# A change to a kernel

A Trainium2 kernel in raw Bass. Each change is traced through the code before it is run; then its result is given, and at the end why.

## The inputs

From the reference program:

~~~python
kernel_name = 'mk_rec_standalone_d1_rec_r8_8d88cc'
_drawn_inputs = setup_inputs
def setup_inputs(seed: int=0):
    np.random.seed(seed)
    _w = jnp.asarray
    def _rec_inputs():
        import jax
        import jax.numpy as jnp
        _rk = jax.random.key(seed)
        r_x = -0.000125008 + 0.999885 * jax.random.normal(jax.random.fold_in(_rk, 1), (2048, 32, 64), jnp.float32)
        return r_x
    r_x = _rec_inputs()
    def _L0_rec_setup():
        import jax, jax.numpy as jnp
        import numpy as np
        B, N_FEAT, D = (2048, 32, 64)
        HID1, HID2, HOF = (1024, 512, 64)
        OUT = 1
        N_PAIRS = N_FEAT * (N_FEAT - 1) // 2
        EPS = 1e-05
        def _batchnorm(h, g, beta):
            m = jnp.mean(h, axis=0)
            v = jnp.var(h, axis=0)
            return g * (h - m) * jax.lax.rsqrt(v + EPS) + beta
        _IU, _JU = np.triu_indices(N_FEAT, k=1)
        key = jax.random.key(seed)
        ks = jax.random.split(key, 16)
        s = 0.02
        return {'x': jax.random.normal(ks[0], (B, N_FEAT, D), dtype=jnp.float32), 'W1': jax.random.normal(ks[1], (N_FEAT * D, HID1), dtype=jnp.float32) * s, 'b1': jnp.zeros((HID1,), jnp.float32), 'g1': jnp.ones((HID1,), jnp.float32), 'beta1': jnp.zeros((HID1,), jnp.float32), 'W2': jax.random.normal(ks[2], (HID1, HID2), dtype=jnp.float32) * s, 'b2': jnp.zeros((HID2,), jnp.float32), 'g2': jnp.ones((HID2,), jnp.float32), 'beta2': jnp.zeros((HID2,), jnp.float32), 'W3': jax.random.normal(ks[3], (HID2, HOF), dtype=jnp.float32) * s, 'b3': jnp.zeros((HOF,), jnp.float32), 'Wc': jax.random.normal(ks[4], (HOF + N_PAIRS, OUT), dtype=jnp.float32) * s, 'bc': jnp.zeros((OUT,), jnp.float32)}
    _L0_rec_all = _L0_rec_setup()
    _L0_rec_in = {k: v for k, v in _L0_rec_all.items() if k in ('W1', 'b1', 'g1', 'beta1', 'W2', 'b2', 'g2', 'beta2', 'W3', 'b3', 'Wc', 'bc')}
    del _L0_rec_all
    return {'r_x': r_x, 'L0_rec_W1': _L0_rec_in['W1'], 'L0_rec_b1': _L0_rec_in['b1'], 'L0_rec_g1': _L0_rec_in['g1'], 'L0_rec_beta1': _L0_rec_in['beta1'], 'L0_rec_W2': _L0_rec_in['W2'], 'L0_rec_b2': _L0_rec_in['b2'], 'L0_rec_g2': _L0_rec_in['g2'], 'L0_rec_beta2': _L0_rec_in['beta2'], 'L0_rec_W3': _L0_rec_in['W3'], 'L0_rec_b3': _L0_rec_in['b3'], 'L0_rec_Wc': _L0_rec_in['Wc'], 'L0_rec_bc': _L0_rec_in['bc']}
def setup_inputs(seed=0):
    import zlib
    import numpy as np
    out = dict(_drawn_inputs(seed))
    spreads = {'L0_rec_b1': (0.0, 2.0),
     'L0_rec_g1': (1.0, 0.6),
     'L0_rec_beta1': (0.0, 2.0),
     'L0_rec_b2': (0.0, 2.0),
     'L0_rec_g2': (1.0, 0.6),
     'L0_rec_beta2': (0.0, 0.8),
     'L0_rec_b3': (0.0, 2.0)}
    factors = {'L0_rec_W1': 2.777, 'L0_rec_W2': 2.77, 'L0_rec_W3': 2.716}
    for name, (base, spread) in spreads.items():
        noise = np.random.default_rng([zlib.crc32(name.encode()), seed]).standard_normal(out[name].shape)
        drawn = base * np.exp(spread * noise) if base else spread * noise
        out[name] = jnp.asarray(drawn.astype(out[name].dtype))
    for name, factor in factors.items():
        out[name] = (out[name] * factor).astype(out[name].dtype)
    return out
~~~

## The kernel

This version passes the check below. Parts that the changes do not touch are left out, as marked.

~~~python
import concourse.bass as bass
from concourse import mybir
from contextlib import ExitStack
FP32 = mybir.dt.float32
FP32R = mybir.dt.float32r
ALU = mybir.AluOpType
ACT = mybir.ActivationFunctionType
AX = mybir.AxisListType
P = 128
B, NF, D = 2048, 32, 64
F = NF * D
H1, H2, HO = 1024, 512, 64
EPS = 1e-5
NT = 512
TILES = B // NT
KT = F // P
DK = P // NF
HALF = H1 // 2
MT = HALF // P
K2 = H1 // P
M2 = H2 // P
XT_SLOTS = 8
HL_SLOTS = 4
W_STAGE = 8
PROD = 2
BLKS = NT // 32
HB = NT // 2
# ... lines 28 to 52 stand in the diff
        def sb(name, shape, dt=FP32):
            return ctx.enter_context(nc.sbuf_tensor(name, shape, dt))
        def sem(name):
            return ctx.enter_context(nc.semaphore(name))
        def row(tiles):
            return tiles.rearrange("p n c -> p (n c)")
        w_hl = sb("w_hl", [P, KT, 2, HALF], FP32R)
        x_hl = sb("x_hl", [P, HL_SLOTS, 2, NT], FP32R)
        xT = sb("xT", [P, XT_SLOTS, NT])
        x_raw = sb("x_raw", [P, BLKS, NT])
        h1 = sb("h1", [P, K2, TILES, NT])
        sum_in = sb("sum_in", [P, TILES, NT])
        pair_prod = sb("pair_prod", [P, PROD, NT])
        h2 = x_raw[:, :, :].rearrange("p (m n) c -> p m n c", m=M2)
# ... lines 67 to 70 left out
        c_full = setup[:, 0, P:2 * P].rearrange("p (j e) -> p j e", e=DK)
        ones = sb("ones", [P, P])
        c_raw = sb("c_raw", [P, NF])
        row_is = sb("row_is", [P, NF])
        wc_pairs = sum_in[:, 0, 0:NC]
        c_rows_of = row(setup[:, 2:TILES, :]).rearrange("p (i j) -> p i j", j=NF)
        c_mask = sb("c_mask", [P, DK])
        c_hl = sb("c_hl", [P, 2, P], FP32R)
        NPAR = 3 * K2 + 3 * M2
        par_rows = setup[0:NPAR, 1, 0:P]
        par = sb("par", [P, NPAR])
        b1_c, g1_c, be1_c = (par[:, i * K2:(i + 1) * K2] for i in range(3))
        b2_c, g2_c, be2_c = (par[:, 3 * K2 + i * M2:3 * K2 + (i + 1) * M2] for i in range(3))
        w3 = xT[:, 0, 0:M2 * HO].rearrange("p (m h) -> p m h", m=M2)
# ... lines 85 to 90 stand in the diff
        bw = sb("bw", [P, M2])
        warm = sb("warm", [P, 1])
        k3 = sb("k3", [P, 1])
        kc = sb("kc", [P, 1])
        st1 = sb("st1", [P, K2, TILES, 6])
        st2 = sb("st2", [P, M2, TILES, 6])
        mv1 = sb("mv1", [P, K2, 2])
        mv2 = sb("mv2", [P, M2, 2])
        ve = sb("ve", [P, K2])
        sd = sb("sd", [P, K2])
        r0 = sb("r0", [P, K2])
        nt = sb("nt", [P, K2])
        a1 = sb("a1", [P, K2])
        c1 = sb("c1", [P, K2])
        b2f = sb("b2f", [P, M2])
        v2 = sb("v2", [P, M2])
        v2_wide = sb("v2_wide", [P, QUAD])
        s2 = sb("s2", [P, M2])
        bws = sb("bws", [P, M2])
        eps_c = sb("eps_c", [P, 1])
        ps = [ctx.enter_context(nc.psum_tensor(f"ps{i}", [P, NT], FP32)) for i in range(8)]
        ps_par = ps[7][:, 0:NPAR]
        ps_c = ps[6][:, 0:P]
        ps_sum = ps[6][:, :]
        ps_b2 = ps[7][:, 64:64 + M2]
# ... lines 116 to 121 stand in the diff
        w_loaded = [sem(f"w_loaded{k}") for k in range(KT)]
        w2_loaded = sem("w2_loaded")
        c_loaded = sem("c_loaded")
        c_rows = sem("c_rows")
        par_loaded = sem("par_loaded")
        l3_loaded = sem("l3_loaded")
        y_stored = sem("y_stored")
        pool_set = sem("pool_set")
        par_turned = sem("par_turned")
        par_ready = sem("par_ready")
        c_split = sem("c_split")
        c_built = sem("c_built")
        c_turned = sem("c_turned")
        x_plus = sem("x_plus")
        turned = sem("turned")
# ... lines 137 to 156 left out
        h_hi = sem("h_hi")
        h_lo = sem("h_lo")
        pe_steps2 = sem("pe_steps2")
        b2_done = sem("b2_done")
        b2_ready = sem("b2_ready")
        m2_done = sem("m2_done")
        h2_ready = sem("h2_ready")
        h2_added = sem("h2_added")
        v2_ready = sem("v2_ready")
        s2_ready = sem("s2_ready")
        s2_summed = sem("s2_summed")
        mv2_ready = sem("mv2_ready")
# ... lines 169 to 178 stand in the diff
        def turned_slot(many, k):
            if many and k >= XT_SLOTS:
                return h1[:, MT + (k - XT_SLOTS) // TILES, (k - XT_SLOTS) % TILES, :]
            return xT[:, k % XT_SLOTS, :]
        def w_stage(w, k):
            if w == 0:
                return h1[:, k // TILES, k % TILES, :]
            return h1[:, K2 - 1 - k % W_STAGE // TILES, k % TILES, :]
        def w1_rows(w, k):
            if w:
                return w1_v[k, :, :, (w - 1) * HALF:w * HALF]
            lo, hi = PARTS[PART_OF[k]]
            return W1[P * lo:P * hi, 0:HALF].rearrange("(a t e) n -> t a e n", t=hi - lo, e=DK)[k - lo]
        def load_part(eng, piece, quarters):
            lo, hi = PARTS[max(piece - 1, 0)]
            groups = HALVES[piece] if piece < 2 else slice(0, BLKS)
            wide = 32 * (hi - lo)
            for q in quarters:
                eng.dma_start(x_raw[32 * q:32 * q + 32, groups, 32 * lo:32 * hi],
                              x_v[0, :, groups, P * lo + q * wide:P * lo + (q + 1) * wide]).then_inc(x_part[piece], 16)
        def load_x(eng, n, quarters, done, cols=slice(0, NT)):
            for q in quarters:
                eng.dma_start(x_raw[32 * q:32 * q + 32, :, cols],
                              x_v[n, :, :, q * NT + cols.start:q * NT + cols.stop]).then_inc(done, 16)
        def reload_x(eng, v, n, quarters):
            eng.wait_ge(turned, v * KT)
            load_x(eng, n, quarters, x_loaded)
        block = ctx.enter_context(nc.Block())
        @block.sync
        def _(sp):
            def load_w1(w, k):
                if w and k >= W_STAGE:
# ... lines 211 to 223 stand in the diff
            for i, v in enumerate((b2, g2, beta2)):
                sp.dma_start(par_rows[3 * K2 + i * M2:3 * K2 + (i + 1) * M2, :],
                             v.rearrange("(m p) -> m p", p=P)).then_inc(par_loaded, 16)
            sp.wait_ge(w_hi, TILES)
            load_w1(1, 0)
# ... lines 229 to 240 stand in the diff
            reload_x(sp, V_B, 0, (0, 1))
            sp.wait_ge(w_hi, 2 * KT)
            sp.wait_ge(w_lo, 2 * KT)
            for k in range(KT):
                load_w1(2, k)
            with sp.Fori(1, TILES) as n:
                reload_x(sp, n + V_B, n, (0, 1))
            sp.wait_ge(turned, V_END * KT)
            sp.dma_start(w2_raw, W2.rearrange("(k p) n -> p k n", p=P)).then_inc(w2_loaded, 16)
            sp.wait_ge(x_lo, V_END * KT)
            sp.dma_start(w3, W3.rearrange("(m p) h -> p m h", p=P)).then_inc(l3_loaded, 16)
# ... lines 252 to 260 stand in the diff
            pool.memset(ident, 0.0).then_inc(pool_set, 1)
            pool.memset(eps_c[:, :], EPS).then_inc(pool_set, 1)
            pool.wait_ge(pool_set, 2)
            pool.affine_select(out=ident, in_=ident, compare_op=ALU.not_equal, fill=1.0, base=0,
                               pattern=[[-1, P]], channel_multiplier=1).then_inc(pool_set, 1)
            pool.affine_select(out=row_is[:, :], in_=ones[:, 0:NF], compare_op=ALU.is_ge, fill=0.0, base=0,
                               pattern=[[-DK, NF]], channel_multiplier=1).then_inc(pool_set, 1)
            pool.wait_ge(pool_set, 5)
            pool.affine_select(out=row_is[:, :], in_=row_is[:, :], compare_op=ALU.is_ge, fill=0.0, base=DK - 1,
                               pattern=[[DK, NF]], channel_multiplier=-1).then_inc(pool_set, 1)
            pool.memset(row(setup[:, 2:TILES, :]), 0.0).then_inc(pool_set, 1)
            pool.memset(c_raw[:, :], 0.0).then_inc(pool_set, 1)
            def lo_of_w1(w, k):
# ... lines 274 to 277 left out
                pool.tensor_tensor(w_hl[:, k, 1, :], w_stage(w, k),
                                   w_hl[:, k, 0, :].bitcast(FP32), ALU.subtract).then_inc(w_lo, 1)
            def x_plus_lo(v, k):
                pool.wait_ge(x_lo, v * KT + k + 1)
                pool.tensor_tensor(turned_slot(True, k), turned_slot(True, k),
                                   x_hl[:, k % HL_SLOTS, 1, :].bitcast(FP32), ALU.add).then_inc(x_plus, 1)
            for k in range(KT):
                lo_of_w1(0, k)
            for k in range(W_AHEAD):
# ... lines 287 to 290 left out
                x_plus_lo(1, k)
            with pool.Fori(2, TILES) as n:
                for k in range(KT):
                    x_plus_lo(n, k)
            for k in range(KT):
                lo_of_w1(2, k)
# ... lines 297 to 303 stand in the diff
                act.wait_ge(w_loaded[k], 16 * (w + 1))
                if w:
                    act.wait_ge(pe_steps, (W_FROM[w] - 1) * KT + k + 1)
                act.copy(w_hl[:, k, 0, :], w_stage(w, k)).then_inc(w_hi, 1)
            def hi_of_half(half, k, ready, done):
                act.wait_ge(ready, k + 1)
                act.copy(x_hl[:, k, 0, COLS[half]], turned_slot(True, k)[:, COLS[half]]).then_inc(done, 1)
            def hi_of_x(v, k, many):
                act.wait_ge(turned, v * KT + k + 1)
                act.wait_ge(pe_steps, v * KT + k - HL_SLOTS + 1)
                act.copy(x_hl[:, k % HL_SLOTS, 0, :], turned_slot(many, k)).then_inc(x_hi, 1)
            def relu1(s, v, n):
                if s:
                    act.wait_ge(prod_done, TILES * KT - LAG + 1)
                for m in range(MT):
# ... lines 319 to 322 left out
                    act.activation(h1[:, s * MT + m, n, :], ps[m][:, :], ACT.Relu,
                                   bias=b1_c[:, s * MT + m:s * MT + m + 1]).then_inc(h1_ready, 1)
# ... lines 325 to 327 left out
            def hi_of_w2(k):
# ... lines 329 to 331 left out
                act.activation(w_hl[:, k, 0, :], w2_raw[:, k, :], ACT.Copy, scale=a1[:, k:k + 1]).then_inc(w2_hi, 1)
            def hi_of_h1(n, k, first):
# ... lines 334 to 339 left out
                act.copy(w_hl[:, K2 + k, 0, :], h1[:, k, n, :]).then_inc(h_hi, 1)
            def relu2(n):
                for m in range(M2):
                    if m < M2 - 1:
                        act.wait_ge(m2_done, n * (M2 - 1) + m + 1)
                    else:
                        act.wait_ge(pe_steps2, (n + 1) * K2)
                    act.activation(h2[:, m, n, :], ps[m][:, :], ACT.Relu, bias=b2f[:, m:m + 1]).then_inc(h2_ready, 1)
            def tile1(s, v, n, n_next):
                many = s == 0
                for k in range(KT):
                    if k == HL_SLOTS - 1:
                        relu1(s, v, n - 1)
                    hi_of_x(v, k, many)
                    if k == TURNED_EARLY + 1 and n_next is not None:
                        reload_x(act, v + 1, n_next, (2, 3))
                    if n_next is None and k == TURNED_EARLY:
                        root(0)
# ... lines 358 to 376 stand in the diff
                    hi_of_w1(0, w)
                if k == X1_LEFT_AT:
                    act.wait_ge(turned, KT // 2)
                    load_x(act, 1, (2, 3), x_left, LEFT)
# ... lines 381 to 392 stand in the diff
                if k == HL_SLOTS - 1:
                    relu1(0, 1, 0)
                hi_of_x(1, k, True)
                if k and k + W_LEAD < KT:
                    hi_of_w1(1, k + W_LEAD)
                if k == TURNED_EARLY + 1:
# ... lines 399 to 401 left out
            for k in range(KT):
                if k == HL_SLOTS - 1:
                    relu1(0, V_B, TILES - 1)
                hi_of_w1(2, k)
# ... lines 406 to 418 left out
            for k in range(K2 // 2, K2):
                hi_of_w2(k)
            with act.Fori(1, TILES) as n:
                for k in range(K2):
                    if k == K2 - 1:
                        act.wait_ge(b2_ready, 1)
# ... lines 425 to 439 stand in the diff
                pe.matmul(acc, w_hi_ap, x_hi_ap, start=start, stop=False)
                pe.matmul(acc, w_hi_ap, x_lo_ap, start=False, stop=False)
                return pe.matmul(acc, w_lo_ap, x_hi_ap, start=False, stop=stop)
            def half_tile(cols, hi_ready, lo_ready, done, first, weights=None):
                for k in range(HALF_K):
                    pe.wait_ge(hi_ready, k + 1)
# ... lines 446 to 449 left out
                    for m in range(MT):
                        wc = slice(m * P, (m + 1) * P)
                        mm = three(ps[m][:, cols], w_hl[:, k, 0, wc], w_hl[:, k, 1, wc],
                                   x_hl[:, k, 0, cols], x_hl[:, k, 1, cols], first and k == 0, False)
                    mm.then_inc(done, 1)
            def tile1(v, pairs=None, weights=None, k_from=0, turn_constants=False):
                for k in range(k_from, KT):
                    hi, lo = x_hl[:, k % HL_SLOTS, 0, :], x_hl[:, k % HL_SLOTS, 1, :]
# ... lines 458 to 462 left out
                    for m in range(MT):
                        if k == 0:
                            pe.wait_ge(h1_ready, (v - 1) * MT + m + 1)
                        wc = slice(m * P, (m + 1) * P)
                        mm = three(ps[m][:, :], w_hl[:, k, 0, wc], w_hl[:, k, 1, wc], hi, lo, k == 0, k == KT - 1)
                        if k == KT - 1 and m < MT - 1:
                            mm.then_inc(m_done, 1)
                    if pairs is not None:
                        if not isinstance(pairs, int) or pairs or k >= 2:
                            pe.wait_ge(prod_done, pairs * KT + k - 1)
                        elif k == 0:
                            pe.wait_ge(c_split, 2)
                        pe.matmul(ps[4 + k % 2][:, :], c_hl[:, 0, :], hi, start=True, stop=False)
                        mm = pe.matmul(ps[4 + k % 2][:, :], c_hl[:, 1, :], hi, start=False, stop=True)
                    mm.then_inc(pe_steps, 1)
                    if turn_constants and k == PAR_AT:
# ... lines 479 to 485 stand in the diff
            for _ in range(WARM_UP):
                pe.matmul(ps[7][:, 0:P], ones[:, :], ones[:, :], start=True, stop=True)
            half_tile(COLS[0], x_hi_a, x_lo_a, pe_steps_a, True, weights=0)
            half_tile(COLS[1], x_hi, x_lo, pe_steps, False)
            tile1(0, weights=0, k_from=HALF_K, turn_constants=True)
            tile1(1, pairs=0, weights=1)
# ... lines 492 to 496 left out
            def step2(n, k, first, m_from=0, m_to=M2):
                pe.wait_ge(h_hi, n * K2 + k + 1)
                pe.wait_ge(h_lo, n * K2 + k + 1)
# ... lines 500 to 502 left out
                for m in range(m_from, m_to):
                    if k == 0:
                        if first:
                            pe.wait_ge(h1_ready, (2 * TILES - 1) * MT + m + 1)
                        else:
                            pe.wait_ge(h2_ready, (n - 1) * M2 + m + 1)
                    cols = slice(m * P, (m + 1) * P)
                    mm = three(ps[m][:, :], w_hl[:, k, 0, cols], w_hl[:, k, 1, cols],
                               w_hl[:, K2 + k, 0, :], w_hl[:, K2 + k, 1, :], k == 0, k == K2 - 1)
                    if k == K2 - 1 and (m < M2 - 1 or m_from):
                        mm.then_inc(m2_done, 1)
                    elif m == M2 - 1 and not m_from:
                        mm.then_inc(pe_steps2, 1)
            for k in range(K2):
                step2(0, k, True)
                if k == K2 - 2:
                    pe.wait_ge(c1w2_added, K2)
                    for m in range(M2):
                        mm = pe.matmul(ps_b2[:, m:m + 1], c1w2[:, m * P:(m + 1) * P], ones[:, 0:1],
                                       start=True, stop=True)
                    mm.then_inc(b2_done, 1)
# ... lines 524 to 536 stand in the diff
            mm.then_inc(y_done, 1)
            pe.wait_ge(s2_ready, 1)
# ... lines 539 to 545 stand in the diff
            def link(ins):
# ... lines 547 to 558 stand in the diff
                    where = table[:, (NF + 1) * i:(NF + 1) * (i + two)].rearrange("p (r c) -> p r c", r=two)[:, :, 1:1 + n]
                    mask = row_is[:, i:i + two].rearrange("p (r o) -> p r o", o=1).to_broadcast([P, two, n])
# ... lines 561 to 566 stand in the diff
                link(dve.tensor_reduce(c_raw[:, 1:NF], c_rows_of.rearrange("p i j -> p j i")[:, 1:NF, :], AX.X, ALU.add))
                for e in range(DK):
                    last = dve.tensor_scalar(c_full[:, :, e], c_raw[:, :], c_mask[:, e:e + 1], 0.5, ALU.mult, ALU.mult)
                last.then_inc(c_built, 1)
            def add_transpose_of_c():
# ... lines 572 to 577 stand in the diff
            def turn(v, k, many, reused=True, pairs_prev=None):
                if k == 0:
                    dve.wait_ge(x_loaded, v * 64)
                if not many and k >= XT_SLOTS:
                    dve.wait_ge(x_lo, v * KT + k - XT_SLOTS + 1)
                elif reused:
                    dve.wait_ge(x_lo, (v - 1) * KT + (k if many or pairs_prev is not None else k + XT_SLOTS) + 1)
                    if pairs_prev is not None:
                        dve.wait_ge(prod_done, pairs_prev * KT + k + 1)
                dve.transpose(turned_slot(many, k),
                              x_raw[:, :, :].rearrange("p b (i d) -> p b i d", d=D)[:, :, :, DK * k:DK * k + DK]
                              ).then_inc(turned, 1)
            def turn_first(k, half=None):
                part = PART_OF[k]
                lo, hi = PARTS[part]
                if k == lo:
                    dve.wait_ge(x_part[part + 1 if half is None else half], 64)
                g = slice(0, BLKS) if half is None else HALVES[half]
                cols = slice(0, NT) if half is None else COLS[half]
                dve.transpose(turned_slot(True, k)[:, cols],
                              x_raw[:, g, 32 * lo:32 * hi].rearrange("p b (a t e) -> p b a t e", t=hi - lo, e=DK)[:, :, :, k - lo, :]
                              ).then_inc(turned_a if half == 0 else turned, 1)
# ... lines 600 to 603 left out
            def lo_of_x(v, k, many, pairs=None, k_before=None):
# ... lines 605 to 607 left out
                dve.wait_ge(pe_steps, v * KT + k - HL_SLOTS + 1)
                dve.tensor_tensor(x_hl[:, k % HL_SLOTS, 1, :], turned_slot(many, k),
                                  x_hl[:, k % HL_SLOTS, 0, :].bitcast(FP32), ALU.subtract).then_inc(x_lo, 1)
            def product(v, n, pairs, k):
# ... lines 612 to 615 left out
                dst = ps_sum if k == 0 else pair_prod[:, k % PROD, :]
                dve.tensor_tensor(dst, ps[4 + k % 2][:, :], turned_slot(True, k), ALU.mult).then_inc(prod_done, 1)
            def add_up(n, pairs, k):
# ... lines 619 to 621 left out
                dve.tensor_tensor(ps_sum if k < KT - 1 else sum_in[:, n, :], ps_sum, pair_prod[:, k % PROD, :],
                                  ALU.add).then_inc(sum_done, 1)
            def stats1(s, v, n, m):
                dve.wait_ge(h1_ready, (v - 1) * MT + m + 1)
                dve.bn_stats(st1[:, s * MT + m, n, :], h1[:, s * MT + m, n, :]).then_inc(st1_done, 1)
            def first_tile():
                turn_first(0, 0)
                turn_first(1, 0)
                for k in range(HALF_K):
                    lo_of_half(0, k, x_hi_a, x_lo_a)
# ... lines 632 to 651 stand in the diff
                        lo_of_x(v, k, many, before[1], KT + k - LAG)
                        product(v - 1, *before, KT + k - LAG)
                    elif k >= LAG and now:
                        lo_of_x(v, k, many, now[1], k - LAG)
                        if k == LAG and before:
                            add_up(*before, KT - 1)
# ... lines 658 to 662 left out
                    for kk in (2 * k + 1, 2 * k + 2):
                        if kk < KT:
                            turn(v, kk, many, True, before and before[1])
                    if k == KT - 1 and not last:
                        turn(v + 1, 0, many_next, True, now and now[1])
# ... lines 668 to 671 left out
                    if stats and HL_SLOTS <= k < HL_SLOTS + MT:
                        stats1(stats[0], v, stats[1], k - HL_SLOTS)
# ... lines 674 to 680 left out
            def aggregate1(m):
                dve.wait_ge(st1_done, (m // MT + 1) * TILES * MT)
                link(dve.bn_aggr(mv1[:, m, :], st1[:, m, :, :].rearrange("p t s -> p (t s)")))
            def fold_scale(g, be, mv, a, c, lo, hi, batch):
                w = hi - lo
                dve.tensor_scalar(ve[:, 0:w], mv[:, lo:hi, 1], EPS, None, ALU.add).then_inc(ve_ready, 1)
                dve.wait_ge(sd_ready, batch + 1)
                link(dve.reciprocal(r0[:, 0:w], sd[:, 0:w]))
                link(dve.tensor_tensor(nt[:, 0:w], r0[:, 0:w], r0[:, 0:w], ALU.mult))
                link(dve.tensor_tensor(nt[:, 0:w], nt[:, 0:w], ve[:, 0:w], ALU.mult))
                link(dve.tensor_scalar(nt[:, 0:w], nt[:, 0:w], -0.5, 1.5, ALU.mult, ALU.add))
                link(dve.tensor_tensor(nt[:, 0:w], nt[:, 0:w], r0[:, 0:w], ALU.mult))
                link(dve.tensor_tensor(a[:, lo:hi], nt[:, 0:w], g[:, lo:hi], ALU.mult))
                link(dve.tensor_tensor(nt[:, 0:w], mv[:, lo:hi, 0], a[:, lo:hi], ALU.mult))
                return dve.tensor_tensor(c[:, lo:hi], be[:, lo:hi], nt[:, 0:w], ALU.subtract)
            def lo_of_w2(k):
                dve.wait_ge(w2_hi, k + 1)
                dve.scalar_tensor_tensor(w_hl[:, k, 1, :], w2_raw[:, k, :], a1[:, k:k + 1],
                                         w_hl[:, k, 0, :].bitcast(FP32), ALU.mult, ALU.subtract).then_inc(w2_lo, 1)
            def add_c1w2(k):
                if k == 0:
                    ins = dve.tensor_scalar(c1w2, w2_raw[:, 0, :], c1[:, 0:1], None, ALU.mult)
                else:
                    dve.wait_ge(c1w2_added, k)
                    ins = dve.scalar_tensor_tensor(c1w2, w2_raw[:, k, :], c1[:, k:k + 1], c1w2, ALU.mult, ALU.add)
                ins.then_inc(c1w2_added, 1)
            def lo_of_h1(n, k):
                dve.wait_ge(h_hi, n * K2 + k + 1)
                dve.tensor_tensor(w_hl[:, K2 + k, 1, :], h1[:, k, n, :], w_hl[:, K2 + k, 0, :].bitcast(FP32),
                                  ALU.subtract).then_inc(h_lo, 1)
# ... lines 711 to 732 left out
            dve.tensor_tensor(b2f[:, :], ps_b2, b2_c, ALU.add).then_inc(b2_ready, 1)
            def stats2(n, m):
                dve.wait_ge(h2_ready, n * M2 + m + 1)
                return dve.bn_stats(st2[:, m, n, :], h2[:, m, n, :])
            with dve.Fori(1, TILES) as n:
                for k in range(K2 - 1):
                    lo_of_h1(n, k)
# ... lines 740 to 745 stand in the diff
            link(dve.tensor_reduce(w3c[:, :], w3p, AX.X, ALU.add))
            link(dve.tensor_tensor(b3p, b3_b, wc_b, ALU.mult))
            link(dve.tensor_reduce(k3[:, :], b3p, AX.X, ALU.add))
            link(dve.tensor_tensor(k3[:, :], k3[:, :], bc_b[:, :], ALU.add))
# ... lines 750 to 757 stand in the diff
                link(dve.reciprocal(r0[:, 0:1], sd[:, 0:1]))
                link(dve.tensor_scalar(nt[:, 0:1], r0[:, 0:1], r0[:, 0:1], ve[:, 0:1], ALU.mult, ALU.mult))
                link(dve.tensor_scalar(nt[:, 0:1], nt[:, 0:1], -0.5, 1.5, ALU.mult, ALU.add))
                if m == M2 - 1:
                    dve.tensor_scalar(v2_wide[:, :], nt[:, 0:1].to_broadcast([P, QUAD]), r0[:, 0:1], gw[:, m:m + 1],
                                      ALU.mult, ALU.mult).then_inc(v2_ready, 1)
# ... lines 764 to 770 stand in the diff
                                                 row(sum_in[:, at, :]), ALU.mult, ALU.add).then_inc(h2_added, 1)
                v2_m = v2_wide[:, 0:1] if m == M2 - 1 else v2[:, m:m + 1]
                if m:
                    dve.tensor_scalar(s2[:, m:m + 1], mv2[:, m, 0:1], v2_m, bws[:, m:m + 1],
                                      ALU.mult, ALU.subtract).then_inc(s2_ready if m == M2 - 1 else s2_summed, 1)
                else:
                    dve.tensor_scalar(s2[:, 0:1], mv2[:, 0, 0:1], v2_m, bw[:, 0:1],
                                      ALU.mult, ALU.subtract).then_inc(s2_summed, 1)
                if m < M2 - 1:
                    dve.wait_ge(s2_summed, m + 1)
                    link(dve.tensor_tensor(bws[:, m + 1:m + 2], bw[:, m + 1:m + 2], s2[:, m:m + 1], ALU.subtract))
            dve.wait_ge(k_done, 1)
            dve.tensor_tensor(kc[:, :], k3[:, :], ps_k, ALU.subtract).then_inc(kc_ready, 1)
            dve.wait_ge(kc_ready, 1)
            dve.wait_ge(y_done, 1)
            dve.tensor_scalar(y_sb[:, Y_COLS[0]], ps[4][:, 0:HB], kc[:, 0:1], None, ALU.add).then_inc(y_ready, 1)
# ... lines 787 to 789 left out
def kernel(**inputs):
# ... lines 791 to 800 left out
    for i, (shape, dtype) in enumerate(_OUTS):
# ... lines 802 to 807 left out
~~~

## The check

Each version is built for the chip and then run in the instruction-level simulator with its race detector on. The run must end, and the outputs must be finite and agree with the reference within bounds. A version can fail by a data race, a semaphore race, a deadlock, NaN or inf, wrong values, a read of memory that it has not written, or a refusal by the build. The simulator fills memory that was never written with NaN and refuses most reads of bytes that still belong to an earlier tile. The race detector takes semaphore waits and drains, with what follows from them, as order. Queue order serves between TensorE's matmuls and transposes, except in the row-tile case below; on another engine it does not order a compute instruction's write after an earlier compute instruction's read, whatever the distance. It also counts as data races, when nothing orders them, two engines on one PSUM bank and 32-partition quadrant, reads included; two matmuls from different row tiles of one tiling mode into one bank and quadrant; and two Pool instructions in which different Q7 cores both read or both write the same 16 partitions, the cores being counted from each operand's start partition. A wait on an engine's compute instruction covers its earlier compute instructions. Most reads of SBUF or PSUM bytes last written under another tensor's name are refused, padding included.

## Change 1, to the kernel above

~~~diff
--- before.py
+++ after.py
@@ -28,25 +28,25 @@
 V_B = TILES
 V_END = V_B + TILES
 LAG = HL_SLOTS
-WARM_UP = 22
+WARM_UP = 15
 NC = NF * (NF - 1) // 2
 HALF_K = HL_SLOTS
 HALVES = (slice(0, BLKS // 2), slice(BLKS // 2, BLKS))
 COLS = (slice(0, HB), slice(HB, NT))
 PARTS = tuple((k, k + 4) for k in range(0, KT, 4))
 PART_OF = [i for i, (lo, hi) in enumerate(PARTS) for _ in range(lo, hi)]
-X_SP = {0: 0, 3: 1, 4: 2, 7: 3, 9: 4}
-WC_AT = 5
 W_WITH = {4: (7,), 5: (8,), 6: (9,), 7: (10, 11), 8: (12, 13), 9: (14, 15)}
-TURN_WITH = {4: (6, 7), 5: (8,), 6: (9, 10), 7: (11,), 8: (12, 13), 9: (14, 15)}
-FILL_WITH = {10: range(0, 16, 2), 11: range(16, NF - 1, 2)}
-C_AT = KT - 4
-PAR_AT = KT - 3
+TURN_WITH = {4: (6,), 5: (7,), 6: (8,), 7: (9,), 8: (10, 11), 9: (12,), 10: (13, 14), 11: (15,)}
+C_AT = HALF_K + 2
+C_TURN_AT = KT // 2
+C_ADD_AT = C_TURN_AT + HL_SLOTS - 1
+PAR_AT = KT - 4
 X1_LEFT_AT, X1_RIGHT_AT = 8, 12
 W_AHEAD, W_LEAD = 4, 3
 LEFT, RIGHT = slice(0, NT // 2), slice(NT // 2, NT)
 TURNED_EARLY = KT // 2
 QUAD = P // TILES
+ADDED = TILES // 2
 def build(nc, x, W1, b1, g1, beta1, W2, b2, g2, beta2, W3, b3, Wc, bc, out):
     ctx = ExitStack()
     with ctx:
@@ -85,6 +85,8 @@
         w3p = xT[:, 1, 0:M2 * HO].rearrange("p (m h) -> p m h", m=M2)
         wc_b, b3_b, b3p = (xT[:, 2, i * HO:(i + 1) * HO] for i in range(3))
         y_sb = xT[:, XT_SLOTS - 1, :]
+        v2_near = pair_prod[:, 0, 0:QUAD]
+        st2_last = pair_prod[:, 1, 0:6 * (TILES + 1)].rearrange("p (t s) -> p t s", s=6)
         bc_b = sb("bc_b", [P, 1])
         w3c = sb("w3c", [P, M2])
         gw = sb("gw", [P, M2])
@@ -116,6 +118,7 @@
         Y_COLS = (slice(0, HB), slice(HB, NT))
         ps_y = [[ps[4 + i][QUAD * n:QUAD * n + QUAD, 0:HB] for n in range(TILES)] for i in range(2)]
         ps_k = ps[0][:, 0:1]
+        ps_right = ps[7][:, 0:HB]
         x_part = [sem(f"x_part{i}") for i in range(len(PARTS) + 1)]
         x_left = sem("x_left")
         x_loaded = sem("x_loaded")
@@ -169,10 +172,15 @@
         k_done = sem("k_done")
         kc_ready = sem("kc_ready")
         y_done = sem("y_done")
+        y_right_done = sem("y_right_done")
+        h2_right = sem("h2_right")
+        v2_near_ready = sem("v2_near_ready")
         y_ready = sem("y_ready")
+        y_right_ready = sem("y_right_ready")
         dve_chain = sem("dve_chain")
         x_v = x.rearrange("(n g j) i d -> n j g (i d)", n=TILES, j=32)
         w1_v = W1.rearrange("(i t e) n -> t i e n", t=KT, e=DK)
+        out_v = out.rearrange("(n c) e -> n (c e)", n=TILES)
         VE = [K2 // 2, K2 // 2]
         W_FROM = (0, 1, V_B)
         AT_W2 = list(range(TURNED_EARLY + 1, KT, 2))
@@ -211,13 +219,21 @@
                     sp.wait_ge(w_hi, w * KT + k - W_STAGE + 1)
                     sp.wait_ge(w_lo, w * KT + k - W_STAGE + 1)
                 sp.dma_start(w_stage(w, k), w1_rows(w, k)).then_inc(w_loaded[k], 16)
-            for k in range(KT):
+            load_w1(0, 0)
+            load_part(sp, 0, (1,))
+            for k in range(1, HALF_K):
                 load_w1(0, k)
-                if k in X_SP:
-                    load_part(sp, X_SP[k], (0, 1))
-                if k == WC_AT:
-                    sp.dma_start(wc_pairs, Wc[HO:HO + NC, :].rearrange("a o -> o a").to_broadcast([P, NC])
-                                 ).then_inc(c_loaded, 16)
+            load_part(sp, 1, (0, 1))
+            load_w1(0, HALF_K)
+            load_part(sp, 2, (0, 1))
+            for k in range(HALF_K + 1, 2 * HALF_K):
+                load_w1(0, k)
+            sp.dma_start(wc_pairs, Wc[HO:HO + NC, :].rearrange("a o -> o a").to_broadcast([P, NC])
+                         ).then_inc(c_loaded, 16)
+            for piece in range(3, len(PARTS) + 1):
+                load_part(sp, piece, (0, 2, 1, 3))
+                for k in range(*PARTS[piece - 1]):
+                    load_w1(0, k)
             for i, v in enumerate((b1, g1, beta1)):
                 sp.dma_start(par_rows[i * K2:(i + 1) * K2, :],
                              v.rearrange("(m p) -> m p", p=P)).then_inc(par_loaded, 16)
@@ -229,12 +245,14 @@
             load_w1(1, 1)
             sp.wait_ge(turned, KT // 2)
             load_x(sp, 1, (0, 1), x_left, LEFT)
-            sp.wait_ge(turned, KT)
-            load_x(sp, 1, (0, 1), x_loaded, RIGHT)
             load_w1(1, 2)
             load_w1(1, 3)
             sp.wait_ge(c_split, 2)
-            for k in range(TILES, KT):
+            load_w1(1, 4)
+            load_w1(1, 5)
+            sp.wait_ge(turned, KT)
+            load_x(sp, 1, (0, 1), x_loaded, RIGHT)
+            for k in range(6, KT):
                 load_w1(1, k)
             with sp.Fori(2, TILES) as n:
                 reload_x(sp, n, n, (0, 1))
@@ -252,9 +270,9 @@
             sp.dma_start(wc_b, Wc[0:HO, :].rearrange("a o -> o a").to_broadcast([P, HO])).then_inc(l3_loaded, 16)
             sp.dma_start(b3_b, b3.rearrange("(o a) -> o a", o=1).to_broadcast([P, HO])).then_inc(l3_loaded, 16)
             sp.dma_start(bc_b[:, :], bc.rearrange("(o a) -> o a", o=1).to_broadcast([P, 1])).then_inc(l3_loaded, 16)
-            sp.wait_ge(y_ready, 2)
-            sp.dma_start(out.rearrange("(n c) e -> n (c e)", n=TILES), y_sb[0:P:QUAD, :]).then_inc(y_stored, 16)
-            sp.wait_ge(y_stored, 16)
+            sp.wait_ge(y_ready, 1)
+            sp.dma_start(out_v[:, Y_COLS[0]], y_sb[0:P:QUAD, Y_COLS[0]]).then_inc(y_stored, 16)
+            sp.wait_ge(y_stored, 32)
         @block.gpsimd
         def _(pool):
             pool.memset(ones[:, :], 1.0).then_inc(pool_set, 1)
@@ -297,7 +315,8 @@
                 x_plus_lo(V_B, k)
         @block.scalar
         def _(act):
-            load_part(act, 0, (2, 3))
+            load_part(act, 0, (0, 2, 3))
+            load_part(act, 1, (2, 3))
             act.wait_ge(pool_set, 1)
             act.copy(warm[:, :], ones[:, 0:1])
             def hi_of_w1(w, k):
@@ -358,19 +377,15 @@
                     if n_next is None and k in AT_W2:
                         hi_of_w2(AT_W2.index(k))
             hi_of_w1(0, 0)
-            load_part(act, 1, (2, 3))
+            load_part(act, 2, (2, 3))
             for k in range(HALF_K):
                 hi_of_half(0, k, turned_a, x_hi_a)
                 if k + 1 < HALF_K:
                     hi_of_w1(0, k + 1)
-                if k == 1:
-                    load_part(act, 2, (2, 3))
             for k in range(HALF_K):
                 hi_of_half(1, k, turned, x_hi)
                 if k:
                     hi_of_w1(0, HALF_K - 1 + k)
-                if k in (1, 3):
-                    load_part(act, 3 + k // 2, (2, 3))
             for k in range(HALF_K, KT):
                 hi_of_x(0, k, True)
                 for w in W_WITH.get(k, ()):
@@ -381,12 +396,12 @@
                 if k == X1_RIGHT_AT:
                     act.wait_ge(turned, KT)
                     load_x(act, 1, (2, 3), x_loaded, RIGHT)
-                if KT - 3 <= k < KT - 1:
+                if k == C_ADD_AT + 1:
+                    act.wait_ge(c_built, 2)
+                    act.copy(c_hl[:, 0, :], c_full[:, :, :].rearrange("p j e -> p (j e)")).then_inc(c_split, 1)
+                if k >= KT - 3:
                     hi_of_w1(1, k - KT + 3)
-            act.wait_ge(c_built, 2)
-            act.copy(c_hl[:, 0, :], c_full[:, :, :].rearrange("p j e -> p (j e)")).then_inc(c_split, 1)
-            for k in range(2, W_AHEAD):
-                hi_of_w1(1, k)
+            hi_of_w1(1, W_AHEAD - 1)
             act.wait_ge(par_ready, 1)
             act.wait_ge(w_lo, KT)
             for k in range(KT):
@@ -425,15 +440,18 @@
                         relu2(n - 1)
                     hi_of_h1(n, k, False)
             for m in range(M2):
+                cols = slice(0, NT) if m < M2 - 1 else Y_COLS[0]
                 act.wait_ge(m2_done, (TILES - 1) * (M2 - 1) + m + 1)
-                act.activation(h2[:, m, TILES - 1, :], ps[m][:, :], ACT.Relu, bias=b2f[:, m:m + 1]).then_inc(h2_ready, 1)
+                act.activation(h2[:, m, TILES - 1, cols], ps[m][:, cols], ACT.Relu, bias=b2f[:, m:m + 1]).then_inc(h2_ready, 1)
                 if m == 0:
                     act.wait_ge(pool_set, 3)
                 act.wait_ge(mv2_ready, m + 1)
                 act.activation(sd[:, 0:1], mv2[:, m, 1:2], ACT.Sqrt, bias=eps_c[:, 0:1]).then_inc(sd_ready, 1)
             act.wait_ge(kc_ready, 1)
-            act.wait_ge(y_done, 2)
-            act.activation(y_sb[:, Y_COLS[1]], ps[5][:, 0:HB], ACT.Identity, bias=kc[:, 0:1]).then_inc(y_ready, 1)
+            act.wait_ge(y_right_done, 1)
+            act.activation(y_sb[:, Y_COLS[1]], ps[5][:, 0:HB], ACT.Identity, bias=kc[:, 0:1]).then_inc(y_right_ready, 1)
+            act.wait_ge(y_right_ready, 1)
+            act.dma_start(out_v[:, Y_COLS[1]], y_sb[0:P:QUAD, Y_COLS[1]]).then_inc(y_stored, 16)
         @block.tensor
         def _(pe):
             def three(acc, w_hi_ap, w_lo_ap, x_hi_ap, x_lo_ap, start, stop):
@@ -479,7 +497,7 @@
                         pe.wait_ge(pool_set, 4)
                         pe.wait_ge(par_loaded, 96)
                         pe.transpose(ps_par, par_rows, ident[0:NPAR, 0:NPAR]).then_inc(par_turned, 1)
-                    if turn_constants and k == C_AT + 1:
+                    if turn_constants and k == C_TURN_AT:
                         pe.wait_ge(c_built, 1)
                         pe.transpose(ps_c, c_full[:, :, :].rearrange("p j e -> p (j e)"), ident).then_inc(c_turned, 1)
             pe.wait_ge(pool_set, 1)
@@ -524,13 +542,29 @@
             with pe.Fori(1, TILES - 1) as n:
                 for k in range(K2):
                     step2(n, k, False)
-            for m in range(M2):
+            for m in range(M2 - 1):
                 for k in range(K2):
                     step2(TILES - 1, k, False, m, m + 1)
+            def last_chunk(acc, cols):
+                wc = slice((M2 - 1) * P, M2 * P)
+                for k in range(K2):
+                    pe.wait_ge(h_hi, (TILES - 1) * K2 + k + 1)
+                    pe.wait_ge(h_lo, (TILES - 1) * K2 + k + 1)
+                    mm = three(acc, w_hl[:, k, 0, wc], w_hl[:, k, 1, wc],
+                               w_hl[:, K2 + k, 0, cols], w_hl[:, K2 + k, 1, cols], k == 0, k == K2 - 1)
+                mm.then_inc(m2_done, 1)
+            pe.wait_ge(h2_ready, (TILES - 1) * M2)
+            last_chunk(ps[M2 - 1][:, Y_COLS[0]], Y_COLS[0])
+            pe.wait_ge(b2_ready, 1)
+            last_chunk(ps_right, Y_COLS[1])
             for n in range(TILES):
-                pe.wait_ge(h2_added, M2 - 2 + n + 1)
+                pe.wait_ge(h2_added, M2 - 2 + min(n, ADDED - 1) + 1)
                 for i, cols in enumerate(Y_COLS):
                     pe.matmul(ps_y[i][n], ones[:, 0:QUAD], sum_in[:, n, cols], start=True, stop=False)
+            pe.wait_ge(v2_near_ready, 1)
+            for i, cols in enumerate(Y_COLS):
+                for n in range(ADDED, TILES):
+                    pe.matmul(ps_y[i][n], v2_near, h2[:, M2 - 2, n, cols], start=False, stop=False)
             pe.wait_ge(v2_ready, 1)
             for n in range(TILES):
                 mm = pe.matmul(ps_y[0][n], v2_wide[:, :], h2[:, M2 - 1, n, Y_COLS[0]], start=False, stop=True)
@@ -539,7 +573,7 @@
             pe.matmul(ps_k, ones[:, :], s2[:, M2 - 1:M2], start=True, stop=True).then_inc(k_done, 1)
             for n in range(TILES):
                 mm = pe.matmul(ps_y[1][n], v2_wide[:, :], h2[:, M2 - 1, n, Y_COLS[1]], start=False, stop=True)
-            mm.then_inc(y_done, 1)
+            mm.then_inc(y_right_done, 1)
         @block.vector
         def _(dve):
             chain = [0]
@@ -547,12 +581,11 @@
                 chain[0] += 1
                 ins.then_inc(dve_chain, 1)
                 dve.wait_ge(dve_chain, chain[0])
-            def fill_c(rows):
-                if rows.start == 0:
-                    dve.wait_ge(pool_set, 8)
-                    dve.wait_ge(c_loaded, 16)
+            def fill_c():
+                dve.wait_ge(pool_set, 8)
+                dve.wait_ge(c_loaded, 16)
                 table = c_rows_of.rearrange("p i j -> p (i j)")
-                for i in rows:
+                for i in range(0, NF - 1, 2):
                     n = NF - 1 - i
                     at = i * (2 * NF - i - 1) // 2
                     two = min(2, n)
@@ -561,6 +594,7 @@
                     dve.tensor_tensor(where, wc_pairs[:, at:at + two * n].rearrange("p (r c) -> p r c", r=two), mask,
                                       ALU.mult).then_inc(c_rows, 1)
             def build_c():
+                fill_c()
                 dve.wait_ge(pool_set, 4)
                 link(dve.tensor_reduce(c_mask[:, :], ident.rearrange("p (i e) -> p e i", e=DK), AX.X, ALU.max))
                 dve.wait_ge(c_rows, NF // 2)
@@ -572,6 +606,7 @@
                 dve.wait_ge(c_turned, 1)
                 c_rows = c_full[:, :, :].rearrange("p j e -> p (j e)")
                 dve.tensor_tensor(c_rows, c_rows, ps_c, ALU.add).then_inc(c_built, 1)
+            def lo_of_c():
                 dve.wait_ge(c_split, 1)
                 dve.tensor_tensor(c_hl[:, 1, :], c_full[:, :, :].rearrange("p j e -> p (j e)"),
                                   c_hl[:, 0, :].bitcast(FP32), ALU.subtract).then_inc(c_split, 1)
@@ -632,20 +667,24 @@
                     turn_first((k + 2) % HALF_K, (k + 2) // HALF_K)
                 for k in range(HALF_K):
                     lo_of_half(1, k, x_hi, x_lo)
-                    turn_first(k + 2, 1 if k + 2 < HALF_K else None)
+                    if k + 2 < HALF_K:
+                        turn_first(k + 2, 1)
+                turn_first(HALF_K)
+                turn_first(HALF_K + 1)
                 for k in range(HALF_K, KT):
                     lo_of_x(0, k, True)
+                    if k == C_AT:
+                        build_c()
                     for kk in TURN_WITH.get(k, ()):
                         turn_first(kk)
-                    if k in FILL_WITH:
-                        fill_c(FILL_WITH[k])
-                    if k == C_AT:
-                        build_c()
-                add_transpose_of_c()
+                    if k == C_ADD_AT:
+                        add_transpose_of_c()
+                    if k == C_ADD_AT + 1:
+                        lo_of_c()
+                dve.wait_ge(x_left, 64)
+                turn(1, 0, True)
                 dve.wait_ge(par_turned, 1)
                 dve.tensor_copy(par[:, :], ps_par).then_inc(par_ready, 1)
-                dve.wait_ge(x_left, 64)
-                turn(1, 0, True)
             def tile1(v, many, now=None, before=None, stats=None, many_next=True, last=False):
                 for k in range(KT):
                     if k < LAG and before:
@@ -740,6 +779,17 @@
                 for m in range(M2):
                     stats2(n - 1, m)
                 lo_of_h1(n, K2 - 1)
+            def stats_of_last_chunk():
+                m, n = M2 - 1, TILES - 1
+                link(dve.tensor_copy(st2_last[:, 0:n, :], st2[:, m, 0:n, :]))
+                dve.wait_ge(h2_ready, TILES * M2)
+                dve.bn_stats(st2_last[:, n, :], h2[:, m, n, Y_COLS[0]])
+                dve.wait_ge(m2_done, (TILES - 1) * (M2 - 1) + M2 + 1)
+                dve.tensor_scalar(h2[:, m, n, Y_COLS[1]], ps_right, b2f[:, m:m + 1], 0.0,
+                                  ALU.add, ALU.max).then_inc(h2_right, 1)
+                dve.wait_ge(h2_right, 1)
+                link(dve.bn_stats(st2_last[:, n + 1, :], h2[:, m, n, Y_COLS[1]]))
+                return st2_last
             dve.wait_ge(l3_loaded, 64)
             wc_m = wc_b.rearrange("p (m h) -> p m h", m=1).to_broadcast([P, M2, HO])
             link(dve.tensor_tensor(w3p, w3, wc_m, ALU.mult))
@@ -750,8 +800,12 @@
             link(dve.tensor_tensor(gw[:, :], g2_c, w3c[:, :], ALU.mult))
             link(dve.tensor_tensor(bw[:, :], be2_c, w3c[:, :], ALU.mult))
             for m in range(M2):
-                link(stats2(TILES - 1, m))
-                dve.bn_aggr(mv2[:, m, :], st2[:, m, :, :].rearrange("p t s -> p (t s)")).then_inc(mv2_ready, 1)
+                if m == M2 - 1:
+                    groups = stats_of_last_chunk()
+                else:
+                    link(stats2(TILES - 1, m))
+                    groups = st2[:, m, :, :]
+                dve.bn_aggr(mv2[:, m, :], groups.rearrange("p t s -> p (t s)")).then_inc(mv2_ready, 1)
                 dve.wait_ge(mv2_ready, m + 1)
                 link(dve.tensor_scalar(ve[:, 0:1], mv2[:, m, 1:2], EPS, None, ALU.add))
                 dve.wait_ge(sd_ready, 3 + m)
@@ -764,7 +818,10 @@
                     dve.wait_ge(v2_ready, 1)
                 else:
                     link(dve.tensor_scalar(v2[:, m:m + 1], nt[:, 0:1], r0[:, 0:1], gw[:, m:m + 1], ALU.mult, ALU.mult))
-                    for at in [slice(0, TILES)] if m < M2 - 2 else [slice(n, n + 1) for n in range(TILES)]:
+                    if m == M2 - 2:
+                        dve.tensor_scalar(v2_near, nt[:, 0:1].to_broadcast([P, QUAD]), r0[:, 0:1], gw[:, m:m + 1],
+                                          ALU.mult, ALU.mult).then_inc(v2_near_ready, 1)
+                    for at in [slice(0, TILES)] if m < M2 - 2 else [slice(n, n + 1) for n in range(ADDED)]:
                         if m and at.start == 0:
                             dve.wait_ge(h2_added, m)
                         dve.scalar_tensor_tensor(row(sum_in[:, at, :]), row(h2[:, m, at, :]), v2[:, m:m + 1],
~~~

### Trace

1. The hunks in order.
 - Constants: WARM_UP is 15. TURN_WITH is spread out. C_AT=6, C_TURN_AT=8, C_ADD_AT=11, PAR_AT=12, ADDED=2. X_SP, WC_AT and FILL_WITH go.
 - Buffers: `v2_near` and `st2_last` are views of pair_prod, and `ps_right` is ps[7][:, 0:256].
 - Semaphores: y_right_done, h2_right, v2_near_ready, y_right_ready. `out_v` is new.
 - SP: first loads of W1 and x are reordered, and `load_w1(1, 4)`, `load_w1(1, 5)` move before `wait_ge(turned, KT)`. The output store is halved.
 - ACT: x parts move, the split of c moves to k=12, the last relu takes 256 columns for m=3, and half of the output store is added.
 - PE: c is transposed at k=8 and the parameters at k=12. `last_chunk` runs twice, and v2_near matmuls are added.
 - DVE: fill_c is joined to build_c at k=6, the c add is at k=11, lo_of_c at k=12. Last-chunk statistics and v2_near are new.

2. x_part counts. Do all five pieces still reach 64?
 - Piece 0: SP quarter 1, ACT 0,2,3, giving 64.
 - Pieces 1 and 2: SP (0,1), ACT (2,3), giving 64 each.
 - Pieces 3 and 4: SP alone, four quarters, giving 64.
 - W1: k=0, 1..3, 4, 5..7, 8..11, 12..15, each once. Closed.

3. Turns of the first tile. After the halves `turned`=4, and `turn_first(4)`, `turn_first(5)` make 6. At DVE k=4 the turn of 6 follows, at k=8 those of 10 and 11, at k=11 that of 15, so `turned`=16. ACT `hi_of_x(0, k)` needs k+1. For k=6 it needs 7, given after lo_of_x(0,4). For k=12 it needs 13, given at k=10. No cycle here.

4. c chain. build_c at DVE k=6 needs pool_set 8 and c_loaded 16, and the Wc DMA is issued after W1 k=7. PE waits `c_built, 1` after its step 8. The add runs after lo_of_x(0,11). ACT at k=12 waits `c_built, 2` and increments c_split to 1, then lo_of_c makes it 2. ACT has already issued hi_of_x(0,12), which DVE k=12 needs. No cycle.

5. What does `c_split >= 2` protect on SP? `load_w1(1, 4)` writes `w_stage(1, 4)` = h1[:, 7 - 4%8//4, 0] = h1[:, 6, 0, :], and `load_w1(1, 5)` writes h1[:, 6, 1, :]. The definition of `setup` is left out, so its place has to be inferred from printed uses.
 - It has TILES rows of 512: `setup[:, 0, P:2 * P]` is c_full, `setup[0:NPAR, 1, 0:P]` is par_rows, rows 2 and 3 hold the c table.
 - h1 chunks 0..3 are the stage of W1 pass 0. Chunks 4 and 5 are turned slots 8..15. Chunk 7 is written by load_w1(1,0..3), two of them before any c wait.
 - Row 0 of sum_in holds wc_pairs, read while rows 2 and 3 are filled.
 - The passing code places `sp.wait_ge(c_split, 2)` exactly before k=TILES, the first k that lands in chunk 6.
 - These fit only setup = h1[:, 6] among the h1 chunks. The printed names leave no other reason for the wait.

6. Under that placement, who still reads setup row 1 when c_split reaches 2? The reader is PE: `pe.wait_ge(par_loaded, 96)` then `pe.transpose(ps_par, par_rows, ident[0:NPAR, 0:NPAR])`.
 - Before: PAR_AT=13 and the c transpose at C_AT+1=13, the parameter transpose first in the text. c_turned came after it in PE order, the c add waited for c_turned, and c_split 2 came after the add. So c_split 2 implied that par_rows had been read.
 - After: the c transpose is at k=8 and the parameter transpose at k=12, after that step's matmuls. c_turned now says only that PE reached step 8.

7. Does another edge into c_split 2 cover PE step 12? lo_of_c follows lo_of_x(0,12), which waits `pe_steps >= 12-4+1 = 9`. ACT's hi_of_x(0,12) waits for the same 9, then `turned, 16`, then c_built 2. c_turned comes from PE k=8. Nothing names par_turned: the DVE wait `dve.wait_ge(par_turned, 1)` now stands after lo_of_c and after turn(1,0). PE step 12 itself needs the lo of k=12, so its transpose tends to come late: three PE steps (9, 10, 11) and the twelve matmuls of step 12 can all lie between pe_steps=9 and the transpose.

8. Does SP have another wait before load 5? Its printed waits are w_hi 4, `turned, 8`, and c_split 2. In load_w1 the waits apply only to `w and k >= W_STAGE`, that is k>=8, so k=5 has none. SP then waits `turned, KT`, after the two DMAs, and that is a DVE fact already true by DVE k=11.
 - The DMA of W1 rows into h1[:, 6, 1, :] and the PE read of par_rows are therefore unordered.
 - The six parameter DMAs into the same bytes are unordered with it too: only PE waits for par_loaded 96. DMAs from one engine complete in no fixed order, as the Trainium skill states under "Two DMAs through the same engine are not ordered".
 - If ident is the first 128 columns of row 0 (its definition is left out), load_w1(1,4) overwrites that operand of the same transpose as well.

9. The end of the kernel, `last_chunk`. m2_done: 3 tiles of 3 = 9, chunks m=0..2 make 12, left 13, right 14. ACT waits 9+3+1=13 for m=3, DVE waits 9+4+1=14. Both fit. The left half overwrites ps[3] after `h2_ready >= 12`, the relu of tile 2. The right half goes to ps[7] after b2_ready, so the ps_b2 read is done.

10. h2_added: m=0,1 give 2, and m=2 adds rows 0 and 1, giving 4. PE waits 3,4,4,4. Rows 2 and 3 lack m=2 in sum_in, and the v2_near matmuls for n=2,3 add it. These accumulate after the start matmul in the same row, with stop deferred to the v2_wide matmul. Values close.

11. st2_last has five groups of six: three full ones copied, then two of 256 columns each. DVE waits h2_ready 16 for the left one and h2_right for its own right half. PE reads that half after v2_ready, a later DVE increment. The output: y_stored reaches 32 from the SP and ACT stores, each behind its own wait.

12. Weighing. The counts and the tail close. Steps 6 to 8 leave a DMA write over par_rows with no edge from the transpose that reads them, nor from the DMAs that write them. The missing order does not depend on timing, so the race detector should meet it in the first tile. Any wrong gamma, beta or bias would come only later. The residual doubt is the unseen line that places setup. The forecast is a data race.

Verdict before the run: it fails with a data race (chance of passing: 7 in 100).

### Result

The version failed with a data race.

~~~text
RaceCondition: Single-core race (core 0)
WRITE(h1) without proper synchronization with prior op WRITE(h1) that updates par_loaded to 16, but this WRITE only waited on par_loaded >= 0. Both are SDMA packets (numbered per (queue, engine) ring, over the whole run, in the order their producers registered them): prior is packets on HWDGE queue of SP (qSPDynamicHW) engines 0,1,2,3,4,5,6,7 (#30 on engine 0); current is packets on HWDGE queue of SP (qSPDynamicHW) engines 0,1,2,3,4,5,6,7,8,9,10,11,12,13,14,15 (#43 on engine 0): the two DMAs spray these bytes over their engines differently (or the simulator does not know which engine moves whi [cut]
Prior Instruction I-82 :  SP DMACopy out=[dt.float32@h1_set+12800:[[16384, 8], [1, 128]]] in=[dt.float32@in_L0_rec_b1_dram_set:[[128, 8], [1, 128]]] queue=qSPDynamicHW mode=Copy oob_is_err=True cce_op=AluOpType.bypass single_packet=False ant_dge_precooked=True  update:S[par_loaded]+=16
Current Instruction I-98 :  SP DMACopy out=[dt.float32@h1_set+12800:[[16384, 128], [1, 1], [1, 512]]] in=[dt.float32@in_L0_rec_W1_dram_set+20480:[[65536, 32], [1024, 4], [1, 512]]] queue=qSPDynamicHW mode=Copy oob_is_err=True cce_op=AluOpType.bypass single_packet=False ant_dge_precooked=False  update:S[w_loaded5]+=16
~~~

## Trying a fix

Steps 6 to 8 found it: I-82 writes par_rows, updating par_loaded to 16, and I-98, updating w_loaded5, is load_w1(1, 5). The cut message shows no par_loaded wait. SP needs par_turned before load_w1(1, 4), whose bytes likely include ident, the same transpose's operand.

~~~diff
--- before.py
+++ after.py
@@ -249,4 +249,5 @@
             load_w1(1, 3)
             sp.wait_ge(c_split, 2)
+            sp.wait_ge(par_turned, 1)
             load_w1(1, 4)
             load_w1(1, 5)
~~~

PE increments par_turned after waiting for par_loaded 96 and reading par_rows and ident, so the wait orders both W1 loads after the six DMAs and the transpose. PE step 12 needs only first-tile data and parameter loads issued earlier by SP, so no cycle appears. The later right-half x load is needed only after turn(1, 0). The remaining risk is a hidden fault in the new tail or an unseen line. Chance of passing: 84 in 100.

The patched version passed the check.

The pass confirms that `sp.wait_ge(par_turned, 1)` cures the fault; the patched version was not run on a chip. Whether `load_w1(1, 4)` needs the wait as well rests on a left-out line, the one that places `ident`. The wait holds `load_w1(1, 4)` and everything SP issues behind it, the right-half x load included. `PAR_AT = C_TURN_AT` is another place, untested. "needed only after turn(1, 0)" is false: `turn(1, 0, True)` first waits for `x_loaded` 64. Step 12 also needs `pool_set` 4.

## Why change 1 failed

The deciding rule is the Trainium skill's "Two DMAs through the same engine are not ordered": the completion semaphore says that a DMA's data has landed, and placing both writes on the same queue is no substitute.

Before the change, both transposes stood at step 13, the parameter transpose first in PE order, so `sp.wait_ge(c_split, 2)` carried `pe.wait_ge(par_loaded, 96)` to SP through `c_turned`. A chip is exposed too: the W1 load can overwrite the parameters before PE reads them.

The trace in hindsight. Steps 6 to 8 decided it; step 8 names both the DMA pair and the PE read. The message names only the DMA pair.

Step 3 is false: "For k=12 it needs 13, given at k=10". `TURN_WITH` has `9: (12,)`, so `turned` is 13 at k=9.

Step 5 is false: "two of them before any c wait". All four, `load_w1(1, 0)` to `load_w1(1, 3)`, precede `sp.wait_ge(c_split, 2)`.

Step 5 inferred the left-out definition of `setup`; the message's offset 12800 = 6·2048 + 512 settles row 1 as h1[:, 6, 1, :]. Step 8's remark on `ident` rests on a left-out line, and neither the message nor the pass of the patched version settles it. The last-chunk counts of steps 9 to 11 recount correctly.

To carry over. When a change moves a read of a shared staging buffer, check whether the semaphore that frees the buffer for a DMA still follows every read of the bytes that the DMA overwrites, and the loads that filled them.
